# A change to a kernel

A Trainium2 kernel in raw Bass. Each change is traced through the code before it is run; then its result is given, and at the end why.

## The inputs

From the reference program:

~~~python
kernel_name = 'mk_hybrid_d1_jaxref_r8_1a0f43'
~~~

The reference program's inputs, by name, type and shape:

~~~text
L0_attn_a_x: float32 [2, 1024, 256]
L0_attn_a_Wq: float32 [256, 256]
L0_attn_a_Wk: float32 [256, 256]
L0_attn_a_Wv: float32 [256, 256]
L0_attn_a_Wo: float32 [256, 256]
L0_attn_b_attn_norm_w: float32 [256]
L0_attn_b_Wq: float32 [256, 256]
L0_attn_b_Wk: float32 [256, 256]
L0_attn_b_Wv: float32 [256, 256]
L0_attn_b_conv_q: float32 [256, 4]
L0_attn_b_conv_k: float32 [256, 4]
L0_attn_b_conv_v: float32 [256, 4]
L0_attn_b_Wbeta: float32 [32, 256]
L0_attn_b_out_norm_w: float32 [256]
L0_attn_b_Wout: float32 [256, 256]
L0_attn_b_mlp_norm_w: float32 [256]
L0_attn_b_Wgate: float32 [704, 256]
L0_attn_b_Wup: float32 [704, 256]
L0_attn_b_Wdown: float32 [256, 704]
L0_ffn_w_up_q: int32 [1024, 256]
L0_ffn_w_up_scale: float32 [1024, 4]
L0_ffn_b_up: float32 [1024]
L0_ffn_w_up_lora_a: float32 [256, 16]
L0_ffn_w_up_lora_b: float32 [16, 1024]
L0_ffn_w_down_q: int32 [256, 1024]
L0_ffn_w_down_scale: float32 [256, 16]
L0_ffn_b_down: float32 [256]
L0_ffn_w_down_lora_a: float32 [1024, 16]
L0_ffn_w_down_lora_b: float32 [16, 256]
~~~

## The kernel

This version passes the check below. Parts that the changes do not touch are left out, as marked.

~~~python
import concourse.bass as bass
from concourse import mybir
from contextlib import ExitStack
F32 = mybir.dt.float32
BF16 = mybir.dt.bfloat16
I32 = mybir.dt.int32
ACT = mybir.ActivationFunctionType
ALU = mybir.AluOpType
AX = mybir.AxisListType
B, T, D = 2, 1024, 256
H, DK = 32, 8
W = 128
NB = T // W
BT = B * W
KT = D // 128
HH = D // 128
HPH = H // HH
FF = 1024
FT = FF // 128
RANK = 16
QBLK = 64
INTER = 704
IT = (INTER + 127) // 128
TAPS = 4
C = 4
NC_ = W // C
VH = 2
VR = DK // VH
# ... lines 29 to 36 left out
LOG_EXP_SET = "natural_log_exp_and_others"
LN_EPS, RMS_EPS, L2_MIN2 = 1e-5, 1e-6, 1e-24
HALF = FT // 2
SUB = 32
# ... lines 41 to 46 left out
def layer_program(nc, a):
    with ExitStack() as ctx:
        def sb(name, shape, dt=F32):
            return ctx.enter_context(nc.sbuf_tensor(name, shape, dt))
        def sem(name):
            return ctx.enter_context(nc.semaphore(name))
        q_pieces = nc.dram_tensor("q_pieces", (NB, 3, HH, 128, B, W), BF16, kind="Internal").ap()
        k_pieces = nc.dram_tensor("k_pieces", (3, HH, 128, B, W + T), BF16, kind="Internal").ap()
# ... lines 55 to 58 left out
        ident = sb("ident", [128, 128])
        ones = sb("ones", [128, 128])
        head_sum = sb("head_sum", [128, 128])
        to_lanes = sb("to_lanes", [128, B * HH, 128])
        edge_mask_f = sb("edge_mask_f", [128, 2 * SUB])
        tri_mask_f = sb("tri_mask_f", [128, 2 * W])
        identb = sb("identb", [128, 128], BF16)
        edge_mask = sb("edge_mask", [128, 2 * SUB], BF16)
        tri_mask = sb("tri_mask", [128, 2 * W], BF16)
        stack_cols = sb("stack_cols", [128, 2])
        eps = sb("eps", [128, 6])
        wqkv_a = sb("wqkv_a", [128, KT, 3 * D])
        wo_a = sb("wo_a", [128, KT, D])
        wqkv_b = sb("wqkv_b", [128, KT, 3 * D])
        wbeta = sb("wbeta", [128, KT, B, 128])
        wout_b = sb("wout_b", [128, KT, D])
        wgu = sb("wgu", [128, KT, 2 * INTER])
        wdown_b = sb("wdown_b", [128, IT, D])
        norm_w = sb("norm_w", [128, 3, KT])
        conv_w = sb("conv_w", [128, 3, HH, TAPS])
        w_up = sb("w_up", [128, KT, FF])
        w_dn = sb("w_dn", [128, FT, D])
# ... lines 81 to 85 left out
        tok_c = sb("tok_c", [128, B, D])
        feat_c = sb("feat_c", [128, KT, B, W])
# ... lines 88 to 91 left out
        sq = sb("sq", [128, D])
# ... lines 93 to 100 left out
        x2 = sb("x2", [128, B, D])
        z = sb("z", [128, B, D])
        x2_c = sb("x2_c", [128, B, D])
        z_c = sb("z_c", [128, B, D])
        hid = sb("hid", [128, FT, BT])
        hid_c = sb("hid_c", [128, HALF, BT])
        sqk = sb("sqk", [128, 2, HH * BT])
        conv = sb("conv", [128, 3, HH * BT])
        pieces = conv[:].bitcast(BF16).rearrange("p s (a t) -> p (s a) t", a=2).rearrange("p (s j) t -> p s j t", s=2)
        rest = sqk
        x_next = x2
        tok_next = sqk[:, 0].rearrange("p (b d) -> p b d", b=B)
        q_stack = sb("q_stack", [128, 2, HPH, W], BF16)
        k_stack = sb("k_stack", [128, 2, HPH, 2 * W], BF16)
        v_ext = sb("v_ext", [128, B, 2, H, VE])
# ... lines 116 to 128 left out
        tm = sb("tm", [128, NC_, C, C])
        mm_ = sb("mm_", [128, C, C, NC_])
        tmp_t = sb("tmp_t", [128, NC_, C])
        k_til = sb("k_til", [128, NC_, C, DK])
        tmp_k = prodk.rearrange("p h b q c -> p (h b q c)")[:, 0:NC_ * C * DK].rearrange("p (c i k) -> p c i k", i=C, k=DK)
        lane_buf = sb("lane_buf", [128, NC_ * VR * C * (DK + 1)])
        first = lane_buf[:].rearrange("p (c v i k) -> p c v i k", v=VR, i=C, k=DK + 1)
        tmp_v = sb("tmp_v", [128, NC_, VR, C])
        u_l = sb("u_l", [128, NC_, VR, C])
        pair_l = u_l[:].rearrange("p c v i -> p (c v i)").rearrange("p (a c) -> p a c", c=NC_)
        state = sb("state", [128, NC_ + 1, VR, DK, C + 1])
        out_terms = lane_buf[:, 0:VR * W // 2 * (DK + C)].rearrange("p (v c i e) -> p v c i e", v=VR, i=C, e=DK + C)
        o_l = k_l[:].rearrange("p k t -> p (k t)")[:, 0:VR * W].rearrange("p (v c i) -> p v c i", v=VR, i=C)
        o_t = q_l[:, 0:DK // 2].rearrange("p k t -> p (k t)").rearrange("p (h b t) -> p h b t", h=HH, b=B)
        o_n = q_l[:, DK // 2:DK].rearrange("p k t -> p (k t)").rearrange("p (h b t) -> p h b t", h=HH, b=B)
        gate = probs[:, 0].rearrange("p (i t) -> p i t", i=2)
# ... lines 145 to 153 stand in the diff
        consts_cast = sem("consts_cast")
        weights_scaled = sem("weights_scaled")
        zeroed = sem("zeroed")
        pad_out = sem("pad_out")
        x_loaded = sem("x_loaded")
        x_used = sem("x_used")
        vstep = sem("vstep")
        astep = sem("astep")
        gstep = sem("gstep")
# ... lines 163 to 173 left out
        qkv_done = sem("qkv_done")
        piece1 = sem("piece1")
        rest1 = sem("rest1")
        piece2 = sem("piece2")
        piece3 = sem("piece3")
        v_done = sem("v_done")
# ... lines 180 to 182 left out
        stack_init = sem("stack_init")
# ... lines 184 to 251 left out
        out_stored = sem("out_stored")
        inner = [(i, min(128, INTER - 128 * i)) for i in range(IT)]
        N_UNITS = B * H // 2
        STACK_DMAS = 2 * len(PIECE_PAIRS) + 1
# ... lines 256 to 262 stand in the diff
            (conv_w[:], a["conv_w"]),
            (wqkv_b[:], a["wqkv_b"].rearrange("(k p) n -> p k n", p=128)),
            (wbeta[:], a["wbeta"].rearrange("(k p) b n -> p k b n", p=128)),
            (norm_w[:], a["norm_w"]),
# ... lines 267 to 281 stand in the diff
        def terms_of(engine, cs, steps=range(C)):
            qc = q_l[:].rearrange("p k (c i) -> p i c k", i=C)
            n_c = cs.stop - cs.start
            for i in steps:
                for v in range(VR):
                    engine.tensor_tensor(out_terms[:, v, :, i, 0:DK], state[:, cs, v, :, C], qc[:, i, cs, :], ALU.mult)
                last = engine.tensor_tensor(
                    out_terms[:, :, :, i, DK:DK + C],
                    mm_[:, i, :, cs].rearrange("p j (o c) -> p o c j", o=1).broadcast_to([128, VR, n_c, C]),
                    u_l[:, cs].rearrange("p c v j -> p v c j"), ALU.mult)
# ... lines 292 to 323 stand in the diff
                sp.dma_start(x_next[:], x_v[bass.ds(n, 1)].rearrange("n p b d -> (n p) b d")).then_inc(x_loaded, 16)
            def load_residual(n):
                sp.wait_ge(x_used, n + 1)
                sp.dma_start(x_in[:], x_v[bass.ds(n, 1)].rearrange("n p b d -> (n p) b d")).then_inc(x_again, 16)
            def load_stacks(n, g):
                b, hh = divmod(g, HH)
                sp.dma_start(q_stack[MROW:MROW + 3, g % 2], a["zero_rows"]).then_inc(stacks_in[g % 2], 16)
                for r, (i, j) in enumerate(PIECE_PAIRS):
                    rows = slice(r * DK, (r + 1) * DK)
                    sp.dma_start(q_stack[rows, g % 2], q_pieces[bass.ds(n, 1), i, hh, :, b, :].rearrange(
                        "n (h d) t -> d (n h) t", d=DK)).then_inc(stacks_in[g % 2], 16)
                    sp.dma_start(k_stack[rows, g % 2], k_pieces[j, hh, :, b, bass.ds(n * W, 2 * W)].rearrange(
                        "(h d) t -> d h t", d=DK)).then_inc(stacks_in[g % 2], 16)
            def load_pad(n):
                for ring in range(2):
                    sp.dma_start(k_stack[PADROW:PADROW + 1, ring],
                                 a["pad_row"][:, n * W:(n + 2) * W].rearrange("a (o t) -> a o t", o=1)
                                 .broadcast_to([1, HPH, 2 * W])).then_inc(pad_in, 16)
            def pieces_to_dram(n):
                sp.wait_ge(piece3, n * 2 + 2)
                for p in range(3):
# ... lines 345 to 347 left out
                    for hh in range(HH):
                        sp.dma_start(k_pieces[p, hh, :, :, bass.ds(n * W + W, W)],
                                     pieces[:, 1, p, hh * BT:(hh + 1) * BT].rearrange("p (b t) -> p b t", b=B)
                                     ).then_inc(pieces_out, 16)
            def load_max(n, g):
                sp.wait_ge(m_copied, n * NG + g + 1)
                for j in range(3):
                    sp.dma_start(q_stack[MROW + j:MROW + j + 1, g % 2], m_rows[j * HPH:(j + 1) * HPH, g % 2, :]
# ... lines 356 to 364 left out
            def to_lanes_dma(n, after_c):
                sp.wait_ge(unit_ready, n * 2 + 2)
                sp.wait_ge(silu_ready, n * 3 + 3)
                for s, dst in enumerate((lane_q, lane_k, lane_v)):
                    for hh in range(HH):
                        sp.dma_start(dst[:, hh].rearrange("b p t -> p b t"),
# ... lines 371 to 375 left out
                for src, dst in ((lane_q, q_l), (lane_k, k_l)):
                    sp.dma_start(dst[:].rearrange("p k t -> p (k t)"),
                                 src.rearrange("b hh (h o d) t -> (b hh h) o (d t)", o=1, d=DK)
                                 .broadcast_to([B * H, VH, DK * W])).then_inc(lanes_in, 16)
                sp.dma_start(v_l[:].rearrange("p k t -> p (k t)"),
                             lane_v.rearrange("b hh (h v) t -> (b hh h) (v t)", v=VR)).then_inc(lanes_in, 16)
            def body(t, scan=True, following=True, front=True):
# ... lines 383 to 403 left out
                    load_residual(t + 2)
                if following:
                    to_lanes_dma(n, scan)
                if scan:
# ... lines 408 to 417 stand in the diff
            body(-1, scan=False)
            with sp.Fori(0, NB - 2) as t:
                body(t)
            body(NB - 2, front=False)
            body(NB - 1, following=False, front=False)
            sp.wait_ge(out_stored, 16 * NB + 16)
        @block.gpsimd
        def _(pool):
            pool.memset(q_stack[:], 0.0).then_inc(zeroed, 1)
            pool.memset(v_ext[:], 0.0).then_inc(gstep, 1)
            pool.wait_ge(gstep, 1)
            pool.memset(v_ext[:, :, :, :, DK:DK + 1], 1.0).then_inc(zeroed, 1)
            pool.memset(raw[:], 0.0).then_inc(zeroed, 1)
# ... lines 431 to 437 stand in the diff
                nonlocal steps
                steps += 1
                ins.then_inc(gstep, 1)
                pool.wait_ge(gstep, steps)
            def first_terms(n):
                pool.wait_ge(scanned, n + 1)
                terms_of(pool, slice(0, NC_ // 2)).then_inc(terms_ready, 1)
            def ffn_bias(n):
                pool.wait_ge(x1_ready, n + 1)
                pool.wait_ge(tok_ready, n * 3 + 2)
                for b in range(B):
                    last = pool.tensor_tensor(x1[:, b], x1[:, b], b_dn[:], ALU.add)
                last.then_inc(x1b_ready, 1)
            def residual(n):
                pool.wait_ge(y_ready, n + 1)
                pool.tensor_tensor(x2_c[:], x2_c[:], z_c[:], ALU.add).then_inc(xy_ready, 1)
            def ffn_bias_c(n):
                pool.wait_ge(tok_c_ready, n * 2 + 2)
                for b in range(B):
                    last = pool.tensor_tensor(z_c[:, b], z_c[:, b], b_dn[:], ALU.add)
                last.then_inc(x3b_ready, 1)
            def til(n):
# ... lines 460 to 462 left out
                for j in range(C):
                    for i in range(j, C):
                        dst = first[:, :, :, i, DK] if j == 0 else tmp_v[:, :, :, i]
                        last = pool.tensor_tensor(dst, tm[:, :, i, j:j + 1].broadcast_to([128, NC_, VR]),
                                                  vc[:, :, :, j], ALU.mult)
                    if j:
                        done(last)
                        last = pool.tensor_tensor(first[:, :, :, j:C, DK], first[:, :, :, j:C, DK],
                                                  tmp_v[:, :, :, j:C], ALU.add)
                    done(last)
                pool.nop().then_inc(til_ready, 1)
            def body(t, scan=True, following=True):
# ... lines 475 to 485 left out
                pool.sem_clear(gstep)
            body(-1, scan=False)
            with pool.Fori(0, NB - 2) as t:
                body(t)
            body(NB - 2)
# ... lines 491 to 500 stand in the diff
                steps += 1
                ins.then_inc(astep, 1)
                act.wait_ge(astep, steps)
            def rsqrt(dst, src, tmp, e, scale):
                done(act.activation(tmp, src, ACT.Ln, bias=eps[:, e:e + 1], scale=scale))
                return act.activation(dst, tmp, ACT.Exp, scale=-0.5)
# ... lines 507 to 521 left out
            def hold(n):
                act.wait_ge(z_ready, n + 1)
                act.wait_ge(out_stored, n * 16 + 16)
# ... lines 525 to 532 left out
            def piece_second(n):
                for s in range(2):
                    act.wait_ge(rest1, n * 2 + s + 1)
                    act.copy(pieces[:, s, 1], rest[:, s]).then_inc(piece2, 1)
            def values_out(n):
                act.wait_ge(qkv_done, n * 3 + 3)
                for b in range(B):
                    last = act.copy(v_ext[:, b, 1, :, 0:DK],
                                    bank[2][:, b * D:(b + 1) * D].rearrange("p (h d) -> p h d", d=DK))
                last.then_inc(v_done, 1)
# ... lines 543 to 581 left out
            def ffn(n, lo, hi):
                for i in range(lo, hi):
                    act.wait_ge(hid_done, n * FT + i + 1)
                    act.activation(hid[:, i, :], bank[1 + i % 2][:, 0:BT], ACT.Relu,
                                   bias=b_up[:, i:i + 1]).then_inc(hid_ready, 1)
            def norms_z(n):
# ... lines 588 to 591 left out
                rsqrt(rstd[:], lnv[:], lnt[:], 1, 1.0 / D).then_inc(sq_rstd, 1)
# ... lines 593 to 601 left out
            def silu_twice(n, s):
# ... lines 603 to 605 left out
                if s < 2:
                    act.wait_ge(silu_ready, n * 3 + s + 1)
                    act.activation(sqk[:, s], conv[:, s], ACT.Square).then_inc(sq_ready, 1)
            def l2_norms(n):
                for s in range(2):
# ... lines 611 to 613 left out
                    act.activation(sqk[:, s], sqk[:, s], ACT.Exp, scale=-0.5).then_inc(rn_ready, 1)
# ... lines 615 to 620 left out
            def output_rstd(n):
                act.wait_ge(oss_done, n + 1)
                rsqrt(rs_o[:], bank[6][:, 0:BT], rs_o[:], 1, 1.0 / D).then_inc(ors_ready, 1)
            def y_norm(n):
# ... lines 625 to 627 left out
                rsqrt(rstd_c[:], lnv_c[:], lnt_c[:], 1, 1.0 / D).then_inc(rstd_c_ready, 1)
            def gate_of(n, i):
                m = inner[i][1]
                act.wait_ge(gu_done, n * IT + i + 1)
                if i >= 2:
                    act.wait_ge(act_ready, n * IT + i - 1)
# ... lines 634 to 637 left out
            def ffn_c(n, lo, hi):
                for i in range(lo, hi):
                    act.wait_ge(hid_c_done, n * FT + i + 1)
# ... lines 641 to 644 left out
            def body(t, scan=True, following=True, front=True):
# ... lines 646 to 656 left out
                if following:
                    ffn(n, 2, FT)
# ... lines 659 to 682 left out
                if scan:
                    for i in range(2, IT):
                        gate_of(t, i)
                nc.scalar.preload_act_table_set(LOG_EXP_SET)
# ... lines 687 to 689 left out
                    norm_c(t)
                if following:
                    pairs_out(n)
                if scan:
# ... lines 694 to 708 stand in the diff
                body(t)
            body(NB - 2, front=False)
            body(NB - 1, following=False, front=False)
        AHEAD = 4
# ... lines 713 to 715 left out
        AHEAD = 4
        MAX_AT = [16 + k // PER for k in range(2 * UPG)] + [69 + k // PER for k in range(2 * UPG)]
        PIECES_AT = [(0, 18), (1, 20), (2, 71), (3, 73)]
        OUT_AT, NEXT_AT = (50, 68), (90, 98)
# ... lines 720 to 757 stand in the diff
                steps += 1
                ins.then_inc(vstep, 1)
                return steps
            def done(ins):
                dve.wait_ge(vstep, mark(ins))
            def flat(x):
                return x[:].rearrange("p b d -> p (b d)")
            def variance(src, st, m_v, ready):
                for b in range(B):
                    last = dve.bn_stats(st[:, b], src[:, b])
                done(last)
# ... lines 769 to 771 left out
            def subtract_scale(src, dst, m_v, rs, rs_sem, rs_count):
                dve.wait_ge(rs_sem, rs_count)
                for b in range(B):
                    last = dve.tensor_scalar(dst[:, b], src[:, b], m_v[:, b, 0:1], rs[:, b:b + 1],
                                             ALU.subtract, ALU.mult)
                return last
            def normalise(src, dst, st, m_v, rs, ready, rs_sem, rs_count):
                variance(src, st, m_v, ready)
                return subtract_scale(src, dst, m_v, rs, rs_sem, rs_count)
# ... lines 781 to 785 left out
            def rests_first(n):
                for s in range(2):
                    dve.wait_ge(piece1, n * 2 + s + 1)
                    dve.tensor_tensor(rest[:, s], bank[6 + s][:], pieces[:, s, 0], ALU.subtract).then_inc(rest1, 1)
# ... lines 790 to 799 left out
            def max_piece(n, g, step, before):
                nm = nmx[:, g]
                if step == 0:
                    dve.wait_ge(max_done, n * N_UNITS + (g + 1) * UPG)
                    return mark(dve.tensor_scalar(nm, mx[:, g], -1.0, None, ALU.mult))
                dve.wait_ge(vstep, before)
# ... lines 806 to 813 left out
            def out_scale(n, g):
# ... lines 815 to 818 left out
                dve.tensor_tensor(
                    tok[:, b, hh * 128:(hh + 1) * 128].rearrange("p (h d) -> p h d", d=DK), ov[:, :, 0:DK],
                    rden[:].rearrange("p (h o) -> p h o", o=1).broadcast_to([128, HPH, DK]),
                    ALU.mult).then_inc(o_scaled, 1)
            def first_residual(n):
# ... lines 824 to 826 left out
                dve.nop().then_inc(x1_ready, 1)
                normalise(x1, tok, stats, mv, rstd, vars_ready, rstd_ready, n * 2 + 1).then_inc(tok_ready, 1)
            def second_residual(n, after_c):
# ... lines 830 to 834 left out
                dve.nop().then_inc(x_used, 1)
# ... lines 836 to 843 left out
            def convolve(n, s, front):
# ... lines 845 to 847 left out
                for tap in range(TAPS):
                    for hh in range(HH):
                        src = raw[:, s, hh, :, tap:tap + W]
                        dst = conv[:, s, hh * BT:(hh + 1) * BT].rearrange("p (b t) -> p b t", b=B)
# ... lines 852 to 867 left out
            def units(n):
                for s in range(2):
                    dve.wait_ge(rn_ready, n * 2 + s + 1)
                    dve.tensor_tensor(conv[:, s], conv[:, s], sqk[:, s], ALU.mult).then_inc(unit_ready, 1)
# ... lines 872 to 897 left out
            def inverse_rows(n):
# ... lines 899 to 908 left out
                dve.nop().then_inc(tm_ready, 1)
# ... lines 910 to 939 left out
            def scan(n, lo, hi, following, front):
# ... lines 941 to 944 left out
                for c in range(lo, hi):
# ... lines 946 to 951 left out
                    dve.wait_ge(vstep, at)
# ... lines 953 to 955 left out
                    dve.wait_ge(vstep, at)
# ... lines 957 to 962 left out
                    dve.wait_ge(vstep, at)
# ... lines 964 to 966 left out
                    dve.wait_ge(vstep, at)
                    if (c + 1) * (DK + 1) >= NC_ // 2 * (DK + C) > c * (DK + 1):
                        dve.nop().then_inc(scanned, 1)
# ... lines 970 to 986 left out
            def y_of(n):
                dve.wait_ge(wout_done, n + 1)
                dve.wait_ge(held, n + 1)
                dve.tensor_tensor(flat(z_c), bank[6][:], flat(z_c), ALU.add).then_inc(y_ready, 1)
# ... lines 991 to 996 left out
            def act_of(n, i):
                m = inner[i][1]
                dve.wait_ge(gate_ready, n * IT + i + 1)
                if i == HALF:
                    dve.wait_ge(mlp_half, n + 1)
                dve.tensor_tensor(hid_c[0:m, i % HALF], bank[6 + i % 2][0:m, BT:2 * BT], gate[0:m, i % 2],
                                  ALU.mult).then_inc(act_ready, 1)
# ... lines 1004 to 1018 left out
            def body(t, has_scan=True, following=True, front=True):
# ... lines 1020 to 1032 left out
                if following:
                    out_scale(n, 3)
                    dve.wait_ge(o_scaled, n * 4 + 4)
                    dve.nop().then_inc(tok_ready, 1)
# ... lines 1037 to 1074 left out
                if has_scan:
                    for i in range(HALF, IT):
# ... lines 1077 to 1086 left out
                    inverse_head(n)
                    inverse_rows(n)
                    til_keys(n)
                    scan(n, 0, AHEAD, False, False)
# ... lines 1091 to 1100 stand in the diff
                body(t)
            body(NB - 2, front=False)
# ... lines 1103 to 1121 stand in the diff
                for k in range(KT):
                    for b in range(B):
                        at = (k * B + b) * W
                        last = pe.transpose(dst_bank[:, at:at + W], src[:, b, k * 128:(k + 1) * 128], ident[:])
# ... lines 1126 to 1136 left out
            def to_tokens(dst, src, w, tiles):
                for b in range(B):
                    for k, m in tiles:
                        last = pe.matmul(dst[:, b * D:(b + 1) * D], src[0:m, k, b * W:(b + 1) * W],
                                         w[0:m, k, :], start=(k == 0), stop=(k == tiles[-1][0]))
                return last
            def to_tokens_c(w, tiles, final):
                for b in range(B):
                    for k, m in tiles:
                        last = pe.matmul(bank[4 + b][:, 0:D], hid_c[0:m, k % HALF, b * W:(b + 1) * W],
                                         w[0:m, k, :], start=(k == 0), stop=(k == final))
                return last
            def queries_keys(n, s):
                if s == 0:
                    pe.wait_ge(feat_next, n + 1)
                for hh in range(HH):
                    for k in range(KT):
                        last = pe.matmul(bank[6 + s][:, hh * BT:(hh + 1) * BT],
                                         wqkv_a[:, k, s * D + hh * 128:s * D + (hh + 1) * 128],
                                         fc[:, k], start=(k == 0), stop=(k == KT - 1))
                last.then_inc(qkv_done, 1)
            def values_in(n, b):
                for k in range(KT):
                    last = pe.matmul(bank[2][:, b * D:(b + 1) * D], feat_c[:, k, b, :],
                                     wqkv_a[:, k, 2 * D:3 * D], start=(k == 0), stop=(k == KT - 1))
                if b == B - 1:
                    last.then_inc(qkv_done, 1)
            def scores_max(n, g, lo, hi):
                if lo == 0:
                    pe.wait_ge(stacks_in[g % 2], (n * (NG // 2) + g // 2 + 1) * 16 * STACK_DMAS)
                for v in range(lo, hi):
# ... lines 1168 to 1172 left out
                    for e in range(2):
                        pe.matmul(edges[:, :, e * W:e * W + SUB], identb[:],
                                  edge_mask[:, e * SUB:(e + 1) * SUB].rearrange("p (o s) -> p o s", o=1)
                                  .broadcast_to([128, 2, SUB]), start=(e == 0), stop=False, skip_group_check=True)
                    for hp in range(2):
                        for s in range(W // SUB):
                            last = pe.matmul(pb[s * SUB:(s + 1) * SUB, hp * SPAN:(hp + 1) * SPAN],
                                             q_stack[:, g % 2, 2 * v + hp, s * SUB:(s + 1) * SUB],
# ... lines 1181 to 1183 left out
            def turn_max(n, g):
# ... lines 1185 to 1189 left out
                pe.transpose(bank_b[0:5 * HPH, 0:W], mpieces[:, g].rearrange("p j h -> p (j h)"),
                             identb[:]).then_inc(m_turned, 1)
# ... lines 1192 to 1230 left out
            def attention(n, after_c, front):
                for pair in range(NG // 2):
# ... lines 1233 to 1239 left out
                    if pair == 0:
                        pe.wait_ge(v_done, n + 1)
                        if after_c:
                            pe.wait_ge(out_stored, n * 16)
# ... lines 1244 to 1265 left out
                to_tokens(bank[1], f, wo_a, [(k, 128) for k in range(KT)]).then_inc(wo_done, 1)
                if front:
                    values_in(n + 1, 1)
            def ffn_up(n, lo, hi, front):
                if lo == 0:
                    turn_a(n, 2)
                    pe.wait_ge(x1_ready, n + 1)
                    if front:
                        pe.wait_ge(v_done, n + 2)
                for i in range(lo, hi):
                    if i >= 2:
                        pe.wait_ge(hid_ready, n * FT + i - 1)
# ... lines 1278 to 1281 left out
            def ffn_down(n):
                pe.wait_ge(hid_ready, n * FT + FT)
                to_tokens(bank[3], hid, w_dn, [(k, 128) for k in range(FT)]).then_inc(ffn_done, 1)
# ... lines 1285 to 1298 left out
            def square_sums(n):
                for s in range(2):
                    pe.wait_ge(raw_ready, n * 3 + s + 1)
                    pe.wait_ge(sq_ready, n * 2 + s + 1)
                    pe.matmul(bank[1 + s][:], head_sum[:], sqk[:, s], start=True, stop=True).then_inc(ss_done, 1)
# ... lines 1304 to 1312 left out
            def output_sums(n, front):
                pe.wait_ge(osq_ready, n + 1)
                if front:
                    pe.wait_ge(rest1, n * 2 + 6)
# ... lines 1317 to 1320 left out
            def output_product(n):
                pe.wait_ge(on_ready, n + 1)
                pe.wait_ge(ors_ready, n + 1)
                to_tokens(bank[6], o_n.rearrange("p k b t -> p k (b t)"), wout_b,
                          [(k, 128) for k in range(KT)]).then_inc(wout_done, 1)
            def gate_up(n, i):
# ... lines 1327 to 1330 left out
                if i >= 2:
                    pe.wait_ge(act_ready, n * IT + i - 1)
                for g in range(2):
                    for k in range(KT):
                        last = pe.matmul(bank[6 + i % 2][0:m, g * BT:(g + 1) * BT],
                                         wgu[:, k, g * INTER + 128 * i:g * INTER + 128 * i + m],
                                         fc[:, k], start=(k == 0), stop=(k == KT - 1))
                last.then_inc(gu_done, 1)
            def mlp_down(n, half, following):
                if half == 0:
                    if following:
                        pe.wait_ge(beta_exp, n + 2)
                    pe.wait_ge(act_ready, n * IT + HALF)
                    to_tokens_c(wdown_b, inner[:HALF], IT - 1).then_inc(mlp_half, 1)
                else:
                    pe.wait_ge(act_ready, n * IT + IT)
                    to_tokens_c(wdown_b, inner[HALF:], IT - 1).then_inc(mlp_done, 1)
            def ffn_c_up(n, lo, hi):
                for i in range(lo, hi):
                    if i == 0:
                        pe.wait_ge(feat_c_ready, n * 2 + 2)
                    if i >= 2:
                        pe.wait_ge(hid_c_ready, n * FT + i - 1)
                    for k in range(KT):
                        last = pe.matmul(bank[6 + i % 2][:, 0:BT], w_up[:, k, i * 128:(i + 1) * 128],
                                         fc[:, k], start=(k == 0), stop=(k == KT - 1))
                    last.then_inc(hid_c_done, 1)
            def ffn_c_down(n, half):
                pe.wait_ge(hid_c_ready, n * FT + (half + 1) * HALF)
                to_tokens_c(w_dn, [(k, 128) for k in range(half * HALF, (half + 1) * HALF)], FT - 1
                            ).then_inc((ffn_c_half, ffn_c_done)[half], 1)
            def body(t, scan=True, following=True, front=True):
                n = t + 1
                if following:
                    attention(n, scan, front)
                    ffn_up(n, 0, HALF, front)
                    ffn_up(n, HALF, FT, front)
# ... lines 1368 to 1375 left out
                if scan:
                    turn_c(t, 1)
                    for i in range(IT):
# ... lines 1379 to 1385 left out
                    pairs(n)
                if scan:
                    turn_c(t, 2)
                    ffn_c_up(t, 0, HALF + 2)
# ... lines 1390 to 1400 stand in the diff
            body(NB - 2, front=False)
            body(NB - 1, following=False, front=False)
def kernel(**inputs):
    import numpy as np
# ... lines 1405 to 1410 left out
    rows = lambda v: v.reshape(-1, 128).T
    ar = {
        "x": g[A + "x"],
        "wqkv_a": np.concatenate([g[A + "Wq"].T, g[A + "Wk"].T, g[A + "Wv"].T], axis=1),
        "wo_a": g[A + "Wo"].T,
        "wqkv_b": np.concatenate([g[Bp + "Wq"].T, g[Bp + "Wk"].T, g[Bp + "Wv"].T], axis=1),
        "wout_b": g[Bp + "Wout"].T,
        "wgu": np.concatenate([g[Bp + "Wgate"].T, g[Bp + "Wup"].T], axis=1),
        "wdown_b": g[Bp + "Wdown"].T,
        "norm_w": np.stack([rows(g[Bp + n]) for n in ("attn_norm_w", "out_norm_w", "mlp_norm_w")], axis=1),
        "conv_w": np.stack([g[Bp + n].reshape(HH, 128, TAPS).transpose(1, 0, 2)
                            for n in ("conv_q", "conv_k", "conv_v")], axis=1),
        "q_up": g[Fp + "w_up_q"].T, "s_up": g[Fp + "w_up_scale"].T, "b_up": rows(g[Fp + "b_up"]),
        "lora_a_up": g[Fp + "w_up_lora_a"].T, "lora_b_up": g[Fp + "w_up_lora_b"],
        "q_dn": g[Fp + "w_down_q"].T, "s_dn": g[Fp + "w_down_scale"].T, "b_dn": g[Fp + "b_down"][None],
        "lora_a_dn": g[Fp + "w_down_lora_a"].T, "lora_b_dn": g[Fp + "w_down_lora_b"],
    }
    wb = np.zeros((D, B, B, H, VH), np.float32)
    for b in range(B):
        wb[:, b, b] = g[Bp + "Wbeta"].T[:, :, None]
    ar["wbeta"] = wb.reshape(D, B, B * H * VH)
    p = np.arange(128)
    ar["ident"] = np.eye(128, dtype=np.float32)
    ar["ones"] = np.ones((128, 128), np.float32)
    ar["head_sum"] = (p[:, None] // DK == p[None] // DK).astype(np.float32)
# ... lines 1436 to 1440 left out
    ar["edge_mask"] = np.concatenate([np.where(c32 < q32, -BIG, 0), np.where(c32 > q32, -BIG, 0)], 1).astype(np.float32)
    ar["tri_mask"] = np.concatenate([np.where(p[:, None] < p[None], -BIG, 0),
# ... lines 1443 to 1446 left out
    ar["stack_cols"] = cols
    ar["eps"] = np.tile(np.array([[LN_EPS, RMS_EPS, -L2_MIN2, L2_MIN2, 1, -1]], np.float32), (128, 1))
# ... lines 1449 to 1454 left out
    for name, v in ar.items():
        v = np.ascontiguousarray(v)
        arrays[f"in_{name}"] = v
        aps[name] = nc.dram_tensor(f"in_{name}", v.shape, mybir.dt.from_np(v.dtype), kind="ExternalInput").ap()
    aps["out"] = nc.dram_tensor("out_x", (B, T, D), F32, kind="ExternalOutput").ap()
# ... lines 1460 to 1462 left out
~~~

## The check

Each version is built for the chip and then run in the instruction-level simulator with its race detector on. The run must end, and the outputs must be finite and agree with the reference within bounds. A version can fail by a data race, a semaphore race, a deadlock, NaN or inf, wrong values, a read of memory that it has not written, or a refusal by the build. The simulator fills memory that was never written with NaN and refuses most reads of bytes that still belong to an earlier tile. The race detector takes semaphore waits and drains, with what follows from them, as order. Queue order serves between TensorE's matmuls and transposes, except in the row-tile case below; on another engine it does not order a compute instruction's write after an earlier compute instruction's read, whatever the distance. It also counts as data races, when nothing orders them, two engines on one PSUM bank and 32-partition quadrant, reads included; two matmuls from different row tiles of one tiling mode into one bank and quadrant; and two Pool instructions in which different Q7 cores both read or both write the same 16 partitions, the cores being counted from each operand's start partition. A wait on an engine's compute instruction covers its earlier compute instructions. Most reads of SBUF or PSUM bytes last written under another tensor's name are refused, padding included.

## Change 1, to the kernel above

~~~diff
--- before.py
+++ after.py
@@ -145,9 +145,11 @@
         bank = [ctx.enter_context(nc.psum_tensor(f"bank{i}", [128, 512], F32)) for i in range(8)]
         score_bank = (bank[3], bank[4], bank[6])
         bank_b = bank[0][:, :].bitcast(BF16)
+        early_in = sem("early_in")
         consts_in = sem("consts_in")
         weights_in = sem("weights_in")
         quant_in = sem("quant_in")
+        dequantised = sem("dequantised")
         lora_in = sem("lora_in")
         lora_prod = sem("lora_prod")
         lora_added = sem("lora_added")
@@ -256,7 +258,6 @@
         x_v = a["x"].rearrange("b (n p) d -> n p b d", p=W)
         out_v = a["out"].rearrange("b (n p) d -> n p b d", p=W)
         plain = [
-            (wqkv_a[:], a["wqkv_a"].rearrange("(k p) n -> p k n", p=128)),
             (wo_a[:], a["wo_a"].rearrange("(k p) n -> p k n", p=128)),
             (b_up[:], a["b_up"]),
             (b_dn[:], a["b_dn"].broadcast_to([128, D])),
@@ -267,15 +268,18 @@
             (wout_b[:], a["wout_b"].rearrange("(k p) n -> p k n", p=128)),
             (wgu[:], a["wgu"].rearrange("(k p) n -> p k n", p=128)),
         ]
-        consts = [(ident[:], a["ident"]), (ones[:], a["ones"]), (head_sum[:], a["head_sum"]),
+        early = [(ident[:], a["ident"]), (eps[:], a["eps"])]
+        consts = [(ones[:], a["ones"]), (head_sum[:], a["head_sum"]),
                   (to_lanes[:], a["to_lanes"]), (edge_mask_f[:], a["edge_mask"]),
-                  (tri_mask_f[:], a["tri_mask"]), (stack_cols[:], a["stack_cols"]), (eps[:], a["eps"])]
-        q_up = k_stack[:, 0].rearrange("p a b -> p (a b)").bitcast(I32)
-        q_dn = k_stack[:, 1].rearrange("p a b -> p (a b)").bitcast(I32)
+                  (tri_mask_f[:], a["tri_mask"]), (stack_cols[:], a["stack_cols"])]
+        staged = state[:].rearrange("p c v k j -> p (c v k j)").bitcast(I32)
+        q_up = staged[:, 0:KT * FF]
+        q_dn = staged[:, KT * FF:KT * FF + FT * D]
         s_up = lane_buf[:, 0:KT * FF]
         s_dn = lane_buf[:, KT * FF:KT * FF + FT * D]
-        lora_a_up = sqk[0:RANK, 0, 0:D]
-        lora_b_dn = sqk[0:RANK, 0, D:2 * D]
+        small = u_l[:].rearrange("p c v i -> p (c v i)")
+        lora_a_up = small[0:RANK, 0:D]
+        lora_b_dn = small[0:RANK, D:2 * D]
         lora_b_up = hid[0:RANK, 0:4, :].rearrange("p a b -> p (a b)")
         lora_a_dn = hid[0:RANK, 4:8, :].rearrange("p a b -> p (a b)")
         block = ctx.enter_context(nc.Block())
@@ -292,32 +296,6 @@
             return last
         @block.sync
         def _(sp):
-            for dst, src in consts:
-                sp.dma_start(dst, src).then_inc(consts_in, 16)
-            sp.dma_start(q_up.rearrange("p (k n) -> p k n", k=KT),
-                         a["q_up"].rearrange("(k p) n -> p k n", p=128)).then_inc(quant_in, 16)
-            sp.dma_start(q_dn.rearrange("p (k n) -> p k n", k=FT),
-                         a["q_dn"].rearrange("(k p) n -> p k n", p=128)).then_inc(quant_in, 16)
-            for half in range(128 // QBLK):
-                rows = slice(half * QBLK, (half + 1) * QBLK)
-                for k in range(KT):
-                    sp.dma_start(s_up[rows, k * FF:(k + 1) * FF],
-                                 a["s_up"][2 * k + half:2 * k + half + 1, :].broadcast_to([QBLK, FF])
-                                 ).then_inc(quant_in, 16)
-                for k in range(FT):
-                    sp.dma_start(s_dn[rows, k * D:(k + 1) * D],
-                                 a["s_dn"][2 * k + half:2 * k + half + 1, :].broadcast_to([QBLK, D])
-                                 ).then_inc(quant_in, 16)
-            for dst, src in [(lora_a_up, a["lora_a_up"]), (lora_b_dn, a["lora_b_dn"]),
-                             (lora_b_up, a["lora_b_up"]), (lora_a_dn, a["lora_a_dn"])]:
-                sp.dma_start(dst, src).then_inc(lora_in, 16)
-            sp.wait_ge(zeroed, 1)
-            for p in range(3):
-                for hh in range(HH):
-                    sp.dma_start(k_pieces[p, hh, :, :, 0:W],
-                                 q_stack[:, 0, 0:B, :]).then_inc(pad_out, 16)
-            sp.wait_ge(pad_out, 16 * 3 * HH)
-            sp.wait_ge(stack_init, 2)
             def load_x(n, after_c):
                 if after_c:
                     sp.wait_ge(held, n - 1)
@@ -408,10 +386,21 @@
                     sp.wait_ge(out_ready, t + 1)
                     sp.dma_start(out_v[bass.ds(t, 1)].rearrange("n p b d -> (n p) b d"), z_c[:]
                                  ).then_inc(out_stored, 16)
+            for dst, src in early:
+                sp.dma_start(dst, src).then_inc(early_in, 16)
             load_x(0, False)
+            for dst, src in consts:
+                sp.dma_start(dst, src).then_inc(consts_in, 16)
+            sp.wait_ge(zeroed, 1)
+            for p in range(3):
+                for hh in range(HH):
+                    sp.dma_start(k_pieces[p, hh, :, :, 0:W],
+                                 q_stack[:, 0, 0:B, :]).then_inc(pad_out, 16)
             load_residual(0)
             pieces_to_dram(0)
             sp.wait_ge(pieces_out, 144)
+            sp.wait_ge(pad_out, 16 * 3 * HH)
+            sp.wait_ge(stack_init, 2)
             for g in range(2):
                 load_stacks(0, g)
             load_pad(0)
@@ -431,7 +420,11 @@
             pool.memset(mpieces[:], 0.0).then_inc(zeroed, 1)
             pool.memset(tm[:], 0.0).then_inc(zeroed, 1)
             pool.memset(mm_[:], 0.0).then_inc(zeroed, 1)
-            pool.memset(state[:], 0.0).then_inc(zeroed, 1)
+            pool.memset(state[:, NC_], 0.0).then_inc(zeroed, 1)
+            for dst, src in plain:
+                pool.dma_start(dst, src).then_inc(weights_in, 16)
+            for i, m in inner:
+                pool.dma_start(wdown_b[0:m, i, :], a["wdown_b"][128 * i:128 * i + m, :]).then_inc(weights_in, 16)
             pool.sem_clear(gstep)
             steps = 0
             def done(ins):
@@ -491,10 +484,21 @@
             body(NB - 1, following=False)
         @block.scalar
         def _(act):
-            for dst, src in plain:
-                act.dma_start(dst, src).then_inc(weights_in, 16)
-            for i, m in inner:
-                act.dma_start(wdown_b[0:m, i, :], a["wdown_b"][128 * i:128 * i + m, :]).then_inc(weights_in, 16)
+            nc.scalar.preload_act_table_set(LOG_EXP_SET)
+            act.dma_start(wqkv_a[:], a["wqkv_a"].rearrange("(k p) n -> p k n", p=128)).then_inc(early_in, 16)
+            act.dma_start(q_up.rearrange("p (k n) -> p k n", k=KT),
+                          a["q_up"].rearrange("(k p) n -> p k n", p=128)).then_inc(quant_in, 16)
+            act.dma_start(q_dn.rearrange("p (k n) -> p k n", k=FT),
+                          a["q_dn"].rearrange("(k p) n -> p k n", p=128)).then_inc(quant_in, 16)
+            for half in range(128 // QBLK):
+                rows = slice(half * QBLK, (half + 1) * QBLK)
+                for scales, name, tiles in ((s_up, "s_up", KT), (s_dn, "s_dn", FT)):
+                    src = a[name].rearrange("(k h) n -> h k n", h=128 // QBLK)[half:half + 1]
+                    act.dma_start(scales[rows].rearrange("p (k n) -> p k n", k=tiles),
+                                  src.broadcast_to([QBLK, tiles, src.shape[2]])).then_inc(quant_in, 16)
+            for dst, src in [(lora_a_up, a["lora_a_up"]), (lora_b_dn, a["lora_b_dn"]),
+                             (lora_b_up, a["lora_b_up"]), (lora_a_dn, a["lora_a_dn"])]:
+                act.dma_start(dst, src).then_inc(lora_in, 16)
             steps = 0
             def done(ins):
                 nonlocal steps
@@ -694,15 +698,14 @@
                     turn_c(t, 2)
                     ffn_c(t, 0, FT)
                 act.sem_clear(astep)
-            act.wait_ge(consts_in, 16 * len(consts))
-            act.wait_ge(weights_in, 16 * (len(plain) + IT))
-            nc.scalar.preload_act_table_set(LOG_EXP_SET)
+            act.wait_ge(early_in, 16 * (len(early) + 1))
             norm_next(0)
             turn_next(0)
             piece_first(0, 0, False)
             piece_first(0, 1, False)
             values_out(0)
             piece_second(0)
+            act.wait_ge(weights_in, 16 * (len(plain) + IT))
             act.sem_clear(astep)
             body(-1, scan=False)
             with act.Fori(0, NB - 2) as t:
@@ -720,38 +723,6 @@
         CUTS = (26, 30, NC_)
         @block.vector
         def _(dve):
-            dve.wait_ge(consts_in, 16 * len(consts))
-            dve.tensor_copy(identb[:], ident[:])
-            dve.tensor_copy(edge_mask[:], edge_mask_f[:])
-            dve.tensor_copy(tri_mask[:], tri_mask_f[:]).then_inc(consts_cast, 1)
-            dve.wait_ge(quant_in, 16 * (2 + 2 * (KT + FT)))
-            dve.scalar_tensor_tensor(out=w_up[:].rearrange("p k n -> p (k n)"), in0=q_up, scalar=-7.5,
-                                     in1=s_up, op0=ALU.add, op1=ALU.mult)
-            dve.scalar_tensor_tensor(out=w_dn[:].rearrange("p k n -> p (k n)"), in0=q_dn, scalar=-7.5,
-                                     in1=s_dn, op0=ALU.add, op1=ALU.mult).then_inc(vstep, 1)
-            dve.wait_ge(vstep, 1)
-            dve.wait_ge(lora_prod, 1)
-            for k in range(KT):
-                for c in range(2):
-                    w = w_up[:, k, c * 512:(c + 1) * 512]
-                    dve.tensor_tensor(w, w, bank[2 * k + c][:], ALU.add)
-            for k in range(FT // 2):
-                w = w_dn[:, 2 * k:2 * k + 2, :].rearrange("p a n -> p (a n)")
-                dve.tensor_tensor(w, w, bank[4 + k][:], ALU.add).then_inc(lora_added, 1)
-            dve.wait_ge(weights_in, 16 * (len(plain) + IT))
-            for k in range(KT):
-                for w, i in ((wqkv_b[:, k], 0), (wbeta[:, k], 0), (wout_b[:, k], 1), (wgu[:, k], 2)):
-                    last = dve.tensor_scalar(w, w, norm_w[:, i, k:k + 1], None, ALU.mult)
-            last.then_inc(weights_scaled, 1)
-            dve.wait_ge(zeroed, 7)
-            dve.wait_ge(pad_out, 16 * 3 * HH)
-            dve.tensor_scalar(q_stack[:], q_stack[:], stack_cols[:, 0:1], None, ALU.add).then_inc(stack_init, 1)
-            dve.memset(k_stack[:], 0.0).then_inc(vstep, 1)
-            dve.wait_ge(vstep, 2)
-            dve.tensor_scalar(k_stack[:], k_stack[:], stack_cols[:, 1:2], None, ALU.add).then_inc(stack_init, 1)
-            dve.sem_clear(vstep)
-            dve.nop().then_inc(x_used, 1)
-            dve.nop().then_inc(out_stored, 16)
             steps = 0
             def mark(ins):
                 nonlocal steps
@@ -1091,10 +1062,42 @@
                 if has_scan:
                     result(t)
                 dve.sem_clear(vstep)
+            dve.nop().then_inc(x_used, 1)
+            dve.nop().then_inc(out_stored, 16)
+            dve.wait_ge(early_in, 16 * (len(early) + 1))
             norm_next_vars(0)
             norm_next_apply(0)
+            dve.wait_ge(zeroed, 7)
+            dve.wait_ge(consts_in, 16 * len(consts))
+            dve.wait_ge(pad_out, 16 * 3 * HH)
+            dve.tensor_scalar(q_stack[:], q_stack[:], stack_cols[:, 0:1], None, ALU.add).then_inc(stack_init, 1)
+            done(dve.memset(k_stack[:], 0.0))
+            dve.tensor_scalar(k_stack[:], k_stack[:], stack_cols[:, 1:2], None, ALU.add).then_inc(stack_init, 1)
             rests_first(0)
             rests_second(0)
+            dve.wait_ge(consts_in, 16 * len(consts))
+            dve.tensor_copy(identb[:], ident[:])
+            dve.tensor_copy(edge_mask[:], edge_mask_f[:])
+            dve.tensor_copy(tri_mask[:], tri_mask_f[:]).then_inc(consts_cast, 1)
+            dve.wait_ge(quant_in, 16 * (2 + 2 * (KT + FT)))
+            dve.scalar_tensor_tensor(out=w_up[:].rearrange("p k n -> p (k n)"), in0=q_up, scalar=-7.5,
+                                     in1=s_up, op0=ALU.add, op1=ALU.mult)
+            dve.scalar_tensor_tensor(out=w_dn[:].rearrange("p k n -> p (k n)"), in0=q_dn, scalar=-7.5,
+                                     in1=s_dn, op0=ALU.add, op1=ALU.mult).then_inc(dequantised, 1)
+            dve.wait_ge(dequantised, 1)
+            dve.wait_ge(lora_prod, 1)
+            for k in range(KT):
+                for c in range(2):
+                    w = w_up[:, k, c * 512:(c + 1) * 512]
+                    dve.tensor_tensor(w, w, bank[2 * k + c][:], ALU.add)
+            for k in range(FT // 2):
+                w = w_dn[:, 2 * k:2 * k + 2, :].rearrange("p a n -> p (a n)")
+                dve.tensor_tensor(w, w, bank[4 + k][:], ALU.add).then_inc(lora_added, 1)
+            dve.wait_ge(weights_in, 16 * (len(plain) + IT))
+            for k in range(KT):
+                for w, i in ((wqkv_b[:, k], 0), (wbeta[:, k], 0), (wout_b[:, k], 1), (wgu[:, k], 2)):
+                    last = dve.tensor_scalar(w, w, norm_w[:, i, k:k + 1], None, ALU.mult)
+            last.then_inc(weights_scaled, 1)
             dve.sem_clear(vstep)
             body(-1, has_scan=False)
             with dve.Fori(0, NB - 2) as t:
@@ -1103,19 +1106,6 @@
             body(NB - 1, following=False, front=False)
         @block.tensor
         def _(pe):
-            pe.wait_ge(lora_in, 64)
-            for k in range(KT):
-                for c in range(2):
-                    pe.matmul(bank[2 * k + c][:], lora_a_up[:, k * 128:(k + 1) * 128],
-                              lora_b_up[:, c * 512:(c + 1) * 512], start=True, stop=True)
-            for k in range(FT):
-                last = pe.matmul(bank[4 + k // 2][:, (k % 2) * D:(k % 2 + 1) * D],
-                                 lora_a_dn[:, k * 128:(k + 1) * 128], lora_b_dn, start=True, stop=True)
-            last.then_inc(lora_prod, 1)
-            pe.wait_ge(lora_added, FT // 2)
-            pe.wait_ge(weights_scaled, 1)
-            pe.wait_ge(consts_cast, 1)
-            pe.wait_ge(stack_init, 2)
             f = feat[:].rearrange("p k b t -> p k (b t)")
             fc = feat_c[:].rearrange("p k b t -> p k (b t)")
             def turn(src, dst_bank):
@@ -1390,11 +1380,27 @@
                     ffn_c_down(t, 0)
                     ffn_c_up(t, HALF + 2, FT)
                     ffn_c_down(t, 1)
+            pe.wait_ge(early_in, 16 * (len(early) + 1))
             turn_next(0)
             queries_keys(0, 0)
             queries_keys(0, 1)
             values_in(0, 0)
             values_in(0, 1)
+            pe.wait_ge(rest1, 2)
+            pe.wait_ge(v_done, 1)
+            pe.wait_ge(lora_in, 64)
+            for k in range(KT):
+                for c in range(2):
+                    pe.matmul(bank[2 * k + c][:], lora_a_up[:, k * 128:(k + 1) * 128],
+                              lora_b_up[:, c * 512:(c + 1) * 512], start=True, stop=True)
+            for k in range(FT):
+                last = pe.matmul(bank[4 + k // 2][:, (k % 2) * D:(k % 2 + 1) * D],
+                                 lora_a_dn[:, k * 128:(k + 1) * 128], lora_b_dn, start=True, stop=True)
+            last.then_inc(lora_prod, 1)
+            pe.wait_ge(lora_added, FT // 2)
+            pe.wait_ge(weights_scaled, 1)
+            pe.wait_ge(consts_cast, 1)
+            pe.wait_ge(stack_init, 2)
             body(-1, scan=False)
             with pe.Fori(0, NB - 2) as t:
                 body(t)
~~~

### Trace

1. Hunks in diff order.
 - Two semaphores are added: `early_in` and `dequantised`.
 - `wqkv_a` leaves `plain`.
 - `ident` and `eps` move from `consts` to `early`. `q_up`/`q_dn` move from `k_stack` to `state`. `lora_a_up`/`lora_b_dn` move from `sqk` to `u_l`.
 - sync: the prologue loads are removed. The early and const loads, pad writes and waits are re-added around `load_x(0, False)`.
 - gpsimd: the `state` memset shrinks to `state[:, NC_]`. The `plain` and `wdown_b` DMAs arrive here.
 - scalar: table preload, then the `wqkv_a`, quantised, scale and LoRA DMAs. The scale DMAs are merged. The start waits `early_in`; `weights_in` is waited later.
 - vector: the prologue moves behind `norm_next_apply(0)`, with stack initialisation before `rests_first`.
 - tensor: the LoRA products move behind `values_in(0, 1)`, into banks 0 to 7.

2. Staging sizes. `state` holds 33·4·8·5 elements per partition, 160 per chunk, so chunk `NC_` = 32 starts at element 5120. `q_up` takes 0 to 2047 and `q_dn` 2048 to 4095. Does the Pool memset of chunk 32 touch them? No: 4096 is below 5120. `u_l` holds 32·4·4 = 512 elements, exactly 2·D, so `small` fits. The bitcast to I32 keeps 4-byte elements.

3. `early_in`: sync gives 2·16 for `ident` and `eps`, and scalar gives 16 for `wqkv_a`, 48 in all. Every waiter uses `16 * (len(early) + 1)` = 48, the full total, so partial DMA completions cannot stand in for one another. Count closed.

4. `consts_in`: six entries remain, and the wait is `16 * len(consts)` = 96. `weights_in`: `plain` has lost one entry and both waits use `len(plain) + IT`, while Pool issues the `plain` list and IT = 6 pieces of `wdown_b`. These counts follow their lists. `lora_in`: four DMAs, wait 64.

5. `quant_in`. The old sync code issued 2 quantised loads, and for each of 128 // QBLK = 2 halves KT = 2 plus FT = 8 scale loads: 2 + 2·10 = 22 DMAs, or 352. The old wait `16 * (2 + 2 * (KT + FT))` is 352, exactly that. With the total met exactly in passing code, is there any other source that could supply more? The old prologue accounts for the whole count.

6. The new scalar code: `q_up` gives 16 and `q_dn` gives 16. Then `for half in range(128 // QBLK)` runs twice, and `for scales, name, tiles in ((s_up, "s_up", KT), (s_dn, "s_dn", FT))` runs twice inside it, with one `act.dma_start(...).then_inc(quant_in, 16)` each.
 - half 0: `s_up` brings the value to 48, `s_dn` to 64.
 - half 1: 80, then 96.
 The final value is 96. `tiles` is a dimension inside the access pattern, not a loop.

7. Does the wait follow the merge? The moved vector line reads `dve.wait_ge(quant_in, 16 * (2 + 2 * (KT + FT)))`, which is still 352. The semaphore stops at 96, so VectorE never passes this line. The Trainium skill's DMA page says that a DMA contributes its stated completion increment whatever number of engines it uses, so the transfer shape cannot raise 96 to 352.

8. Consequences. `dequantised` is never raised. `lora_added` is never raised, so TensorE, after issuing the LoRA products, holds at `pe.wait_ge(lora_added, FT // 2)`, which needs 4. `weights_scaled` also stays 0. TensorE cannot start `body(-1)`, so sync's output stores and its closing wait for `16 * NB + 16` = 144 on `out_stored` cannot be met; only the vector nop's 16 is there.

9. Can VectorE reach that line at all? `zeroed` gets q_stack, v_ext ones, raw, mpieces, tm, mm_, state: 7, which meets `wait_ge(zeroed, 7)`. `pad_out` gets 6·16 = 96. `stack_init` gets 2. `rests_first(0)` needs `piece1` from scalar, which needs `qkv_done` from TensorE, which needs only early work. The scalar engine's `weights_in` wait stands behind `piece_second(0)`, so it does not hold this chain. If a hidden line stopped it sooner, the run would still not end.

10. Merged scale source: `rearrange("(k h) n -> h k n", h=2)[half:half+1]` picks row 2k + half, the old row. Its broadcast to `[64, tiles, n]` matches `scales[rows]`, and only a source repeats. The Trainium skill permits a repeated DMA source.

11. LoRA products on banks 0 to 7: bank 2 was read by `values_out`, and banks 6 and 7 by `piece_first` and `rests_first`. `pe.wait_ge(v_done, 1)` and `pe.wait_ge(rest1, 2)` precede them; the second is raised after VectorE's reads, which themselves follow `piece1`. Banks 0 and 1 have no earlier use in the start-up.

12. `v_ext`: Pool memsets it, then `values_out(0)` on ScalarE writes `v_ext[:, b, 1, :, 0:DK]` after `qkv_done` 3. The old start had TensorE wait for `stack_init`, which followed `zeroed` 7. Now TensorE starts after `early_in`, and VectorE waits `zeroed` only after `norm_next_apply(0)`. Does a printed line order the memset before that write? None does; the bodies of `piece_first` and the turns are left out, so an ordering wait there can be neither shown nor excluded. This is a possible data race, decided by unseen lines.

13. Weighing. The one finding settled entirely by printed lines is the 352 wait against 96 increments: it holds on every schedule, and TensorE and sync stay blocked behind it. The `v_ext` order is the second suspicion and would be a data race if no left-out line orders it. The forecast is a run that never ends, with VectorE stopped at `quant_in`.

Verdict before the run: it deadlocks (chance of passing: 2 in 100).

### Result

The version failed with a data race.

~~~text
RaceCondition: Single-core race (core 0)
WRITE(v_ext) without proper synchronization with prior op WRITE(v_ext) which is Pool instruction #6, but this WRITE is only synchronized with Pool instructions through #4.
Prior Instruction I-574 :  PL Memset out=[dt.float32@v_ext_set:[[2048, 128], [1, 2048]]] mode=Const constant=0  update:S[gstep]++1
Current Instruction I-810 : ACT TensorCopy wait:S[qkv_done]>=3 out=[dt.float32@v_ext_set+512:[[2048, 128], [16, 32], [1, 8]]] in=[dt.float32@bank2_set:[[512, 128], [1, 256]]] 
~~~

## Trying a fix

Step 12 names this race: I-574 is Pool's #6 memset of `v_ext`, I-810 the ScalarE copy in `values_out(0)`, ordered only through #4. ScalarE needs `zeroed` 7. Steps 5 to 7 give the separate fault mended too: `quant_in` is awaited at 352 but reaches 96.

~~~diff
--- before.py
+++ after.py
@@ -704,4 +704,5 @@
             piece_first(0, 0, False)
             piece_first(0, 1, False)
+            act.wait_ge(zeroed, 7)
             values_out(0)
             piece_second(0)
@@ -1080,5 +1081,5 @@
             dve.tensor_copy(edge_mask[:], edge_mask_f[:])
             dve.tensor_copy(tri_mask[:], tri_mask_f[:]).then_inc(consts_cast, 1)
-            dve.wait_ge(quant_in, 16 * (2 + 2 * (KT + FT)))
+            dve.wait_ge(quant_in, 16 * (2 + 2 * (128 // QBLK)))
             dve.scalar_tensor_tensor(out=w_up[:].rearrange("p k n -> p (k n)"), in0=q_up, scalar=-7.5,
                                      in1=s_up, op0=ALU.add, op1=ALU.mult)
~~~

All seven `zeroed` increments come from Pool, which waits for nothing from ScalarE, so the new wait orders both `v_ext` memsets before the copy and adds no cycle. The quantised wait becomes 16 * (2 + 2 * 2) = 96, the full total. The main remaining risk is the narrowed `state` memset: left-out scan lines might read a chunk that the old memset cleared. The bank reuse looks covered by `rest1` and `v_done`. Chance of passing: 77 in 100.

The patched version passed the check.

The run confirms that the two mended waits together pass the check; neither hunk was tested alone, and the patched version was not run on a chip. The race is cured. "ScalarE needs `zeroed` 7" overstates it for this race: the second increment already follows both `v_ext` memsets, and 7 also orders the copy after five Pool memsets that do not touch `v_ext`. The forecast's risk over the narrowed `state` memset was a guess at left-out scan lines.

## Why change 1 failed

The check's rule decides: a write needs synchronisation with an earlier write by another engine. Before the change, TensorE's wait for `stack_init`, which VectorE raised after `zeroed` 7, protected the copy, because it preceded every `qkv_done`.

The Trainium skill's architecture page says that engines run in parallel and calls unsynchronised access a real hazard, so a chip may lose values to a late memset; how often was not run.

The trace in hindsight. Step 13 went wrong in its ranking. It put "the 352 wait against 96 increments" first and called the `v_ext` order "the second suspicion". Step 12 had the right pair, then called it "decided by unseen lines". The printed code already leaned the other way: the diff starts the path to `values_out(0)` ahead of the waits that had ordered it, and no printed wait on `zeroed` stood on that path.

The order of discovery was also not weighed. By step 9's own chain, ScalarE's copy needs only early work and does not depend on VectorE passing `quant_in`. A detector that compares waits flags the copy when it is reached, while the hang shows only when nothing moves.

The hang is real by arithmetic in the failing version, though no run showed it. The patched version lacks it: it waits for `16 * (2 + 2 * (128 // QBLK))`, which is 96.

To carry over. When start-up work is moved ahead of an old barrier, list every initialising memset that barrier covered, and find what still orders each one before the other engines' writes and reads of those bytes; where nothing does, add a wait. If a race lies on a path that does not depend on a stuck wait, expect the race to be reported before the hang.
